# A change to a kernel

A Trainium2 kernel in raw Bass. Each change is traced through the code before it is run; then its result is given, and at the end why.

## The inputs

From the reference program:

~~~python
kernel_name = 'mk_xattn_ffn_d1_seqx_r2_4f4bd9'
~~~

The reference program's inputs, by name, type and shape:

~~~text
x: float32 [8, 512, 2048]
ctx_4096: float32 [8, 512, 2048]
L0_ffn_A_w: float32 [512, 2048]
L0_ffn_B_w: float32 [2048, 512]
L0_ffn_Wq_w: float32 [16, 2048]
L0_ffn_keys: float32 [64, 16]
~~~

## The kernel

This version passes the check below. Parts that the changes do not touch are left out, as marked.

~~~python
from contextlib import ExitStack
import numpy as np
import concourse.bass as bass
from concourse import mybir
F32 = mybir.dt.float32
F32R = mybir.dt.float32r
ALU = mybir.AluOpType
ACT = mybir.ActivationFunctionType
B, L, D = 8, 512, 2048
P = 128
CH = 512
GPB = D // CH
GROUPS = B * GPB
LT = L // P
CT = CH // P
TOPK = 12
NEG = -3.0e38
EPS = 1e-5
NFFN, EXPERTS, RANK, RDIM, TOPE = 512, 64, 8, 16, 16
SCALING = 2.0
TOKENS = B * L
TT = TOKENS // P
KD = D // P
KN = NFFN // P
PARTS = 8
RING = 4
ROWS = np.concatenate([np.arange(P), 511 - np.arange(P), 255 - np.arange(P), 256 + np.arange(P)])
LAST_ROW = P
def transform_tables():
# ... lines 30 to 92 left out
    for half, n in enumerate((p, 255 - p)):
# ... lines 94 to 101 left out
    return {
        "fwd": cat(fwd), "lags": cat(lags), "wts": cat(wts), "back": cat(back), "ones": cat([ones]),
        "ident": np.eye(P, dtype=np.float32),
    }
def build_program(nc, x, ctx, a_w, b_w, wq_w, keys, tables, out):
    with ExitStack() as st:
        place = [st]
        def sb(name, shape, dt=F32):
            return place[0].enter_context(nc.sbuf_tensor(name, shape, dt))
        def under(name, shape):
            with nc.sbuf_tensor(name, shape, F32) as buf:
                return buf
        def ps(name, shape):
# ... lines 115 to 121 stand in the diff
        rstd2, shift2 = sb("rstd2", [P, TT]), sb("shift2", [P, TT])
        early = ExitStack()
        place[0] = early
        xfs, v_cyc, v_neg = [None, None], [None, None], [None, None]
        xfs[0], half_fold, stat_in = sb("xf0", [P, 4, CH]), sb("half_fold", [P, 4, CH]), sb("stat_in", [P, LT, CH])
        xfs[1], vf = sb("xf1", [P, 4, CH]), sb("vf", [P, 4, CH])
        fwd, v_last = sb("fwd", [P, 13, P]), sb("v_last", [P, CH])
        v_cyc[0], v_neg[0] = sb("v_cyc0", [P, 6, CH]), sb("v_neg0", [P, 6, CH])
        p_f, lags = sb("p_f", [P, 4, CH]), sb("lags", [P, L])
        sb("apart", [P, CH])
        e, pick = sb("e", [P, CT, L]), sb("pick", [P, CT, L])
        v_neg[1], v_cyc[1] = sb("v_neg1", [P, 6, CH]), sb("v_cyc1", [P, 6, CH])
        w_sb, w_cyc = sb("w_sb", [P, LT, CH]), sb("w_cyc", [P, 4, CH])
        wts = sb("wts", [P, 12, P])
        sb("apart2", [P, 20, P])
        prod = sb("prod", [P, 2, 4, CH])
        r_f, back = sb("r_f", [P, 8, CH]), sb("back", [P, 12, P])
# ... lines 139 to 148 left out
        rows = [sb(f"rows{n}", [P, D]) for n in range(2)]
        xin, cin = sb("xin", [P, D // 2]), sb("cin", [P, D // 2])
# ... lines 151 to 153 left out
        xn, xt = sb("xn", [P, D]), sb("xt", [P, 2, KD, P], F32R)
# ... lines 155 to 169 left out
        start_loaded = [sem(f"start_loaded{n}") for n in range(GPB)]
        tables_loaded, fwd_loaded, x0_half = sem("tables_loaded"), sem("fwd_loaded"), sem("x0_half")
        stat_loaded, stat_used = sem("stat_loaded"), sem("stat_used")
        stat_summed, near_done, var_step = sem("stat_summed"), sem("near_done"), sem("var_step")
        norm_step, root_done, norm_ready = sem("norm_step"), sem("root_done"), sem("norm_ready")
        consts_set, squares_summed = sem("consts_set"), sem("squares_summed")
        x_loaded = [sem(f"x_loaded{n}") for n in range(2)]
        v_loaded, last_loaded, normed = sem("v_loaded"), sem("last_loaded"), sem("normed")
        v1_loaded = sem("v1_loaded")
        x_half, x_ready, v_half, v_ready = sem("x_half"), sem("x_ready"), sem("v_half"), sem("v_ready")
        evac_ready, evac_act, evac_dve, minus_done = sem("evac_ready"), sem("evac_act"), sem("evac_dve"), sem("minus_done")
# ... lines 181 to 186 stand in the diff
        topk_step = [sem(f"topk_step{t}") for t in range(CT)]
        exp_done, inv_done, picked = sem("exp_done"), sem("inv_done"), sem("picked")
        weighted, w_folded, first_folded = sem("weighted"), sem("w_folded"), sem("first_folded")
        even_copied, att_done, stored = sem("even_copied"), sem("att_done"), sem("stored")
        rows_loaded = [[sem(f"rows_loaded{n}_{h}") for h in range(2)] for n in range(RING)]
        small_loaded, xin_loaded, out_stored = sem("small_loaded"), sem("xin_loaded"), sem("out_stored")
        cin_loaded, c_added = sem("cin_loaded"), sem("c_added")
        part_loaded = [sem(f"part_loaded{n}") for n in range(PARTS)]
        part_hi, part_lo, pool_low = sem("part_hi"), sem("part_lo"), sem("pool_low")
        x2_added, stat2_step, root2_done, norm2_ready = (
            sem("x2_added"), sem("stat2_step"), sem("root2_done"), sem("norm2_ready"))
        xn_ready, tp_ready = sem("xn_ready"), sem("tp_ready")
        tp_hi, tp_lo, tp_full = sem("tp_hi"), sem("tp_lo"), sem("tp_full")
        q_ready, q_copied, sc_ready, sc_copied = sem("q_ready"), sem("q_copied"), sem("sc_ready"), sem("sc_copied")
        route_step, gate_exp, gate_step, gate_ready = (
            sem("route_step"), sem("gate_exp"), sem("gate_step"), sem("gate_ready"))
        z_ready, zg_ready, zt_ready, zt_hi_done, zt_lo_done = (
            sem("z_ready"), sem("zg_ready"), sem("zt_ready"), sem("zt_hi_done"), sem("zt_lo_done"))
        out_ready, out_taken = sem("out_ready"), sem("out_taken")
# ... lines 206 to 208 left out
        x_halves = x.rearrange("b l d -> (b l) d").rearrange("(h p) d -> h p d", p=P // 2)
        out_quarters, out_eighths = (out.rearrange("b l d -> (b l) d").rearrange("(h p) d -> h p d", p=P // n) for n in (4, 8))
        out_halves = out.rearrange("b l d -> (b l) d").rearrange("(h p) d -> h p d", p=P // 2)
        def at_tile(arr, t, pieces=2):
            return arr[bass.ds(pieces * t, pieces)].rearrange("h p d -> (h p) d")
# ... lines 214 to 224 left out
        def is_step(i, n):
            return isinstance(i, int) and i == n
# ... lines 227 to 261 left out
                body(k, r, i < GROUPS, i >= 1, i + 1 < GROUPS, k + 2 < B)
        def part_of(n, a, b):
            if n < 4:
# ... lines 265 to 270 stand in the diff
            return 16 * (k + j // RING + 1)
        def tp_at(t, q):
            return 4 * t + q
# ... lines 274 to 281 left out
        def later_tile(u):
            return not (isinstance(u, int) and u + 2 >= TT)
# ... lines 284 to 295 left out
        def _(sp):
# ... lines 297 to 317 left out
            sp.dma_start(ident[:], tables["ident"]).then_inc(tables_loaded, 16)
            sp.dma_start(wts[:].rearrange("p n m -> p (n m)"), tables["wts"]).then_inc(tables_loaded, 16)
            sp.dma_start(back[:].rearrange("p n m -> p (n m)"), tables["back"]).then_inc(tables_loaded, 16)
            def body(k, r, a, b, f, s):
# ... lines 322 to 341 left out
                        load_stat(g // GPB - 1, g % GPB, stat_in[:], stat_loaded)
                if is_step(i, GROUPS - 1):
# ... lines 344 to 350 stand in the diff
            def load_part(n):
                sp.dma_start(part_of(n, a_in, b_in), a_w[n] if n < 4 else b_w[n - 4]).then_inc(part_loaded[n], 16)
# ... lines 353 to 366 stand in the diff
                sp.dma_start(to[:, HALVES[h]], rows[r][:, HALVES[h]]).then_inc(out_stored, 16)
            def last_group(i):
# ... lines 369 to 373 left out
                load_others(0, 0, 0)
# ... lines 375 to 383 left out
                load_others(0, 0, 1)
                sp.wait_ge(prod_ready, prod_w(i, 3) + 1)
# ... lines 386 to 396 stand in the diff
                sp.wait_ge(pair_ready, pair_w(i, 3) + 1)
# ... lines 398 to 407 stand in the diff
            def tile_step(u, k, r, a, b, f):
                if later_tile(u) and not (isinstance(u, int) and u < 2):
                    sp.wait_ge(out_stored, 16 * (2 * u - 2))
                    load_rows(k, 3 + r, 1)
                if later_tile(u) and b:
                    load_others(k, 3 + r, 1)
                if later_tile(u + 1):
                    load_others(k, 4 + r, 0)
# ... lines 416 to 424 left out
            sp.wait_ge(out_stored, 2 * 16 * TT)
        @block.tensor
        def _(pe):
# ... lines 428 to 431 left out
            def turn_tile(t, q):
                if q == 0:
                    pe.wait_ge(xn_ready, t + 1)
                n = tp_at(t, q)
                if is_step(t, 0):
                    if q >= 2:
                        pe.wait_ge(tp_lo, n - 1)
# ... lines 439 to 447 left out
            def queries(t, q):
# ... lines 449 to 454 left out
                pe.wait_ge(tp_full, tp_at(t, q) + 1)
# ... lines 456 to 460 left out
            def body(k, r, a, b, f, s):
                i = 4 * k + 3 + r
                v = att_sb if is_step(i, 1) else vf
                def ctx_cyclic():
                    pe.wait_ge(v_ready, i + 1)
                    for n, fold in enumerate((0, 3, 2, 1)):
                        if n < 2:
                            if not is_step(i, 0):
                                pe.wait_ge(picked, CT * (i - 1) + n + 1)
# ... lines 470 to 485 left out
                def ctx_negacyclic(blocks):
                    for n in blocks:
# ... lines 488 to 492 left out
                        first, second = (3, 1) if n % 2 == 0 else (0, 2)
                        nc.tensor.matmul(evac_ps[n % 2][:], fwd[:, t, :], v[:, first, :], start=True, stop=False)
                        nc.tensor.matmul(evac_ps[n % 2][:], fwd[:, t + 1, :], v[:, second, :], start=False, stop=True).then_inc(evac_ready, 1)
                def turn_last():
                    pe.wait_ge(picked, CT * (GROUPS - 1) + 2)
# ... lines 498 to 500 left out
                    for l in (1, 3, 0, 2):
                        if l == 0:
                            pe.wait_ge(picked, CT * GROUPS)
# ... lines 504 to 533 left out
                def first_corr():
# ... lines 535 to 538 left out
                    for t in (0, 1):
                        if not is_step(i, 0):
                            pe.wait_ge(picked, CT * (i - 1) + 3 + t)
# ... lines 542 to 544 left out
                    for t in (0, 1):
                        lag_share(t, 2)
                        lag_share(t, 3).then_inc(lag_ready, 1)
                def second_corr():
                    for t in (2, 3):
# ... lines 550 to 552 left out
                        lag_share(t, 1).then_inc(lag_ready, 1)
# ... lines 554 to 641 left out
            def tile_step(u, k, r, a, b, f):
# ... lines 643 to 648 left out
                elif a and not is_step(u, 1):
                    for q in range(4):
                        queries(u, q)
                    pe.wait_ge(tp_lo, tp_at(u, 3) + 1)
                def turn_z():
                    pe.wait_ge(zg_ready, u)
                    for m in range(KN):
                        last = nc.tensor.transpose(zt_ps[:, m, :], zg[:, m * P:(m + 1) * P], ident[:])
# ... lines 657 to 659 left out
                if a:
                    if not (is_step(u, 0) or is_step(u, 1)):
                        pe.wait_ge(tp_hi, tp_at(u, 3) + 1)
                    if is_step(u, 2):
                        pe.wait_ge(out_taken, out_at(0, 1) + 1)
                    for kt in range(KD):
# ... lines 666 to 672 stand in the diff
                            for q in range(4):
                                queries(1, q)
                            pe.wait_ge(tp_lo, tp_at(1, 3) + 1)
                            turn_z()
                        if is_step(u, 0) and kt % 4 == 0:
                            pe.wait_ge(part_hi, kt // 4 + 1)
                            pe.wait_ge(part_lo, kt // 4 + 1)
                        if is_step(u, 0) and kt == 4:
                            score_experts()
                        last = split_mm(z_bank(u)[:], xt[:, 0, kt, :], xt[:, 1, kt, :], a_hi[:, kt, :], a_lo[:, kt, :],
                                        kt == 0, kt == KD - 1)
                        if is_step(u, 0) and kt in (3, 7, 11):
# ... lines 685 to 714 left out
        def _(dve):
            held = [0]
            def hold(sem_, value):
                dve.wait_ge(sem_, value)
                nc.vector.memset(pace[:, held[0] % 32:held[0] % 32 + 1], 0.0)
                held[0] += 1
# ... lines 721 to 725 left out
            def means(m):
                for j in range(LT):
                    nc.vector.bn_aggr(norm_x[0][:, j, :], bn_x[:, j, :, :].rearrange("p g s -> p (g s)")).then_inc(norm_step, 1)
            def later_sums(m):
                dve.wait_ge(stat_used, LT * (GPB * m + 1))
                dve.wait_ge(norm_ready, NORM_OPS * m)
                nc.vector.tensor_reduce(norm_x[0][:, :, 0], sum_x[:], mybir.AxisListType.X, ALU.add).then_inc(norm_step, 1)
                nc.vector.tensor_reduce(total_x[:, 0, :], square_x[:], mybir.AxisListType.X, ALU.add).then_inc(squares_summed, 1)
            def first_normalizers():
# ... lines 735 to 738 left out
                nc.vector.tensor_tensor(near, near, root, ALU.mult).then_inc(norm_ready, 1)
                dve.wait_ge(norm_ready, 1)
                nc.vector.tensor_tensor(near, near, root, ALU.mult).then_inc(norm_ready, 1)
                dve.wait_ge(norm_ready, 2)
                nc.vector.scalar_tensor_tensor(rstd[:], near, 1.5, root, ALU.add, ALU.mult).then_inc(norm_ready, 2)
                dve.wait_ge(norm_ready, 4)
                nc.vector.tensor_tensor(shift[:], mv[:, :, 0], rstd[:], ALU.mult).then_inc(norm_ready, 1)
            def first_fold():
                xf = xfs[0]
                for n in range(2):
                    dve.wait_ge(normed, 2 * n + 2)
                    nc.vector.tensor_tensor(half_fold[:, n, :], xf[:, 2 * n, :], xf[:, 2 * n + 1, :], ALU.add)
                    nc.vector.tensor_tensor(half_fold[:, 2 + n, :], xf[:, 2 * n, :], xf[:, 2 * n + 1, :], ALU.subtract).then_inc(x_half if n else x0_half, 1)
# ... lines 752 to 754 left out
                nc.vector.tensor_tensor(xf[:, 2:4, :], half_fold[:, 0:4:2, :], half_fold[:, 1:4:2, :], ALU.subtract).then_inc(x_ready, 1)
            def invert(m):
                dve.wait_ge(root_done, 3 * m + 3)
                nc.vector.reciprocal(norm_x[1][:, :, 1], norm_x[1][:, :, 1]).then_inc(norm_step, 1)
            nc.vector.memset(pace[:], 0.0)
            for q, buf in enumerate((e[:], pick[:], p_f[:], r_f[:, 4:8, :])):
                dve.wait_ge(start_loaded[q], 16)
                statistics(buf, q, 0 if q == GPB - 1 else None)
            hold(stat_used, LT)
            means(0)
            invert(0)
            first_normalizers()
# ... lines 767 to 772 stand in the diff
                                        ALU.subtract).then_inc(part_lo, 1)
            def tile_low(t, q):
                dve.wait_ge(tp_hi, tp_at(t, q) + 1)
                part = slice(4 * q, 4 * q + 4)
                nc.vector.tensor_tensor(xt[:, 1, part, :], tp_ps[bank_of(t, q)][:], xt[:, 0, part, :].bitcast(F32),
                                        ALU.subtract).then_inc(tp_lo, 1)
            def half_statistics(t, slot, h):
                dve.wait_ge(x2_added, 2 * t + h + 1)
                for q in (2 * h, 2 * h + 1):
# ... lines 782 to 803 stand in the diff
                def products(idx, pair, vs, cos_plus=0.0, sin_plus=0.0):
                    c_ps, s_ps = (pair_ps[:, 2 * pair + part, :].unsqueeze(1).broadcast_to((P, 2, CH)) for part in range(2))
                    slot = prod[:, pair, :, :]
                    if not (isinstance(idx, int) and idx < 2):
                        dve.wait_ge(add_done, idx - 1)
                    if cos_plus:
                        nc.vector.scalar_tensor_tensor(slot[:, 0:2, :], c_ps, cos_plus, vs[:, 0:2, :], ALU.add, ALU.mult)
                    else:
                        nc.vector.tensor_tensor(slot[:, 0:2, :], c_ps, vs[:, 0:2, :], ALU.mult)
                    if sin_plus:
                        op = nc.vector.scalar_tensor_tensor(slot[:, 2:4, :], s_ps, sin_plus, vs[:, 1:3, :], ALU.add, ALU.mult)
# ... lines 815 to 817 left out
                def evac_sin(n, i=i, cur=cur):
# ... lines 819 to 823 left out
                    nc.vector.scalar_tensor_tensor(v_neg[cur][:, 3 * n + 1, :], v_last[:], ones[:, n:n + 1], evac_ps[1][:],
                                                   ALU.mult, ALU.add).then_inc(evac_dve, 1)
                def add_constant():
# ... lines 827 to 829 left out
                    nc.vector.tensor_tensor(dc, dc, lag_ps[0][0:1, :], ALU.add).then_inc(dc_ready, 1)
                def cosine_sums(tiles):
                    for second in (0, 1):
                        for t in tiles:
# ... lines 834 to 836 left out
                            if not second:
                                dve.wait_ge(cos_copied, CT * i + t + 1)
# ... lines 839 to 843 left out
                def half_sums(tiles, stages):
                    for second in stages:
                        for t in tiles:
                            high = lag_ps[t % 2][:].rearrange("p (h s n) -> p h s n", s=2, n=P)[:, :, 0, :]
                            low, total = (e[:, t, h * 2 * P:(h + 1) * 2 * P].rearrange("p (h n) -> p h n", n=P) for h in (1, 0))
                            if not second:
                                dve.wait_ge(low_copied, CT * i + t + 1)
# ... lines 851 to 884 left out
                def pick_weights(t):
                    dve.wait_ge(topk_step[t], topk_at(i, 5))
                    nc.vector.scalar_tensor_tensor(e[:, t, :], left_in(t), NEG, e[:, t, :],
                                                   ALU.is_equal, ALU.mult).then_inc(picked, 1)
# ... lines 889 to 953 left out
                    sums_of((0, 1))
                if b:
# ... lines 956 to 962 stand in the diff
                            dve.wait_ge(evac_act, 6 * i)
                            dve.wait_ge(evac_dve, 2 * i)
# ... lines 965 to 978 left out
                def add_att():
                    dve.wait_ge(even_copied, i)
                    dve.wait_ge(pair_ready, pair_out(i, 1) + 1)
                    nc.vector.tensor_tensor(att_sb[:, 0:2, :], att_sb[:, 2:4, :], pair_ps[:, 2:4, :], ALU.add)
                    nc.vector.tensor_tensor(att_sb[:, 2:4, :], att_sb[:, 2:4, :], pair_ps[:, 2:4, :], ALU.subtract).then_inc(att_done, 1)
                if last_step:
                    part_low(0)
                    tile_low(0, 0)
                    tile_low(0, 1)
# ... lines 988 to 999 stand in the diff
                    if woven:
                        topk(1, 2)
# ... lines 1002 to 1038 left out
            def tile_step(u, k, r, a, b, f):
                def route():
# ... lines 1041 to 1045 left out
                    nc.vector.tensor_scalar(best_neg[:], best[:, 0:1], -1.0, None, ALU.mult).then_inc(route_step, 1)
# ... lines 1047 to 1051 left out
                def gate_z():
# ... lines 1053 to 1056 left out
                    nc.vector.tensor_scalar(gate[:], rest[:], NEG, gate_inv[:], ALU.is_equal, ALU.mult).then_inc(gate_step, 1)
                    dve.wait_ge(gate_step, 2 * u + 2)
                    nc.vector.tensor_tensor(gate[:], gate[:], score_exp[:], ALU.mult).then_inc(gate_ready, 1)
# ... lines 1060 to 1063 left out
                    nc.vector.tensor_tensor(zg[:].rearrange("p (e r) -> p e r", r=RANK),
                                            z_bank(u)[:].rearrange("p (e r) -> p e r", r=RANK),
                                            gate[:].unsqueeze(2).broadcast_to((P, EXPERTS, RANK)), ALU.mult).then_inc(zg_ready, 1)
                def add_out(q):
                    cols = slice(q * 512, (q + 1) * 512)
                    dve.wait_ge(out_ready, out_at(u - 1, q) + 1)
                    nc.vector.scalar_tensor_tensor(rows[r][:, cols], out_bank_of(u, q)[:], SCALING, rows[r][:, cols],
                                                   ALU.mult, ALU.add).then_inc(out_taken, 1)
                def zt_low():
                    dve.wait_ge(zt_hi_done, u)
# ... lines 1074 to 1094 stand in the diff
                    add_out(1)
                    tile_low(2, 2)
                    tile_low(2, 3)
                    half_statistics(3, 3, 0)
                    add_out(2)
# ... lines 1100 to 1106 stand in the diff
                    route()
                if f:
                    tile_low(u + 1, 0)
                    tile_low(u + 1, 1)
# ... lines 1111 to 1113 left out
                if f:
                    tile_low(u + 1, 2)
                if later_tile(u):
                    half_statistics(u + 2, (r + 3) % RING, 0)
                add_out(1)
                if f:
                    tile_low(u + 1, 3)
                if later_tile(u):
                    half_statistics(u + 2, (r + 3) % RING, 1)
                    tile_mean(u + 2)
# ... lines 1124 to 1130 stand in the diff
            def norm(k, r, off, tiles, src=None):
                for j in tiles:
                    t = slice(j, j + 1)
                    part = xfs[(3 + r + off) % 2][:, j, :]
                    nc.scalar.activation(part, part if src is None else src[:, j, :], ACT.Identity, bias=shift[:, t], scale=rstd[:, t]).then_inc(normed, 1)
# ... lines 1136 to 1139 left out
            def row_sums(g):
# ... lines 1141 to 1146 left out
                if g % GPB == 0:
                    act.wait_ge(stat_summed, LT * (g + 1 - GPB))
                    nc.scalar.activation(near_mean[:], sum_x[:, :, 0], ACT.Copy, scale=-float(GPB)).then_inc(near_done, 1)
# ... lines 1150 to 1155 left out
            def root(m):
                mv, y = norm_x
                act.wait_ge(norm_step, NORM_STEPS * m + LT)
                nc.scalar.activation(y[:, :, 0], mv[:, :, 1], ACT.Identity, bias=consts[:, 0:1], scale=-0.5).then_inc(root_done, 1)
                nc.scalar.activation(mv[:, :, 0], mv[:, :, 0], ACT.Copy, scale=-1.0).then_inc(root_done, 1)
                act.wait_ge(root_done, 3 * m + 1)
                nc.scalar.activation(y[:, :, 1], y[:, :, 0], ACT.Sqrt, scale=-2.0).then_inc(root_done, 1)
            def part_high(n):
                act.wait_ge(part_loaded[n], 16)
                nc.scalar.activation(part_of(n, a_hi, b_hi), part_of(n, a_in, b_in), ACT.Copy).then_inc(part_hi, 1)
            def tile_high(t, q):
                n = tp_at(t, q)
                act.wait_ge(tp_ready, n + 1)
                nc.scalar.activation(xt_full[:, q, :, :], tp_ps[bank_of(t, q)][:], ACT.Copy).then_inc(tp_full, 1)
                act.wait_ge(tp_full, n + 1)
                nc.scalar.activation(xt[:, 0, 4 * q:4 * q + 4, :], xt_full[:, q, :, :], ACT.Copy).then_inc(tp_hi, 1)
# ... lines 1172 to 1178 stand in the diff
                                     scale=rstd2[:, col]).then_inc(xn_ready, 1)
            act.wait_ge(consts_set, 3)
            nc.scalar.activation(inv_sum[:, 0:1], consts[:, 1:2], ACT.Sqrt)
            root(0)
            act.wait_ge(norm_ready, NORM_OPS)
            norm(-1, 1, 0, range(LT), e)
            def body(k, r, a, b, f, s):
# ... lines 1186 to 1190 left out
                def minus(dst, src, n):
                    act.wait_ge(evac_act, n)
                    nc.scalar.activation(dst, src, ACT.Copy, scale=-1.0).then_inc(minus_done, 1)
# ... lines 1194 to 1198 left out
                def weigh(g, t):
                    act.wait_ge(inv_done, CT * g + t + 1)
                    act.wait_ge(picked, CT * g + t + 1)
                    nc.scalar.activation(e[:, t, :], e[:, t, :], ACT.Copy, scale=inv_sum[:, t:t + 1]).then_inc(weighted, 1)
                def edges(g, tiles):
                    for t in tiles:
                        act.wait_ge(weighted, CT * g + t + 1)
                        first, second, third, fourth = (e[:, t, n * P:n * P + 1] for n in range(4))
                        nc.scalar.activation(third, third, ACT.Identity, bias=first, scale=-1.0).then_inc(edges_done, 1)
                        nc.scalar.activation(pick[:, t, P:P + 1], second, ACT.Identity, bias=fourth).then_inc(edges_done, 1)
                        nc.scalar.activation(pick[:, t, 3 * P:3 * P + 1], fourth, ACT.Identity, bias=second, scale=-1.0).then_inc(edges_done, 1)
                def lag_copies(tiles):
                    for t in tiles:
                        act.wait_ge(lag_ready, CT * i + t + 1)
# ... lines 1213 to 1218 left out
                def big_exp(g, t):
                    act.wait_ge(topk_step[t], topk_at(g, 2))
                    nc.scalar.activation(e[:, t, :], e[:, t, :], ACT.Exp, bias=neg_max[:, t:t + 1]).then_inc(exp_done, 1)
# ... lines 1222 to 1256 left out
                if a:
# ... lines 1258 to 1262 left out
                    if not is_step(i, 0):
                        act.wait_ge(picked, CT * (i - 1) + 3)
                    nc.scalar.activation(lag_ps[0][0:1, :], v_last[0:1, :], ACT.Copy, scale=float(L)).then_inc(dc_scaled, 1)
# ... lines 1266 to 1285 left out
                if is_step(i, GROUPS):
                    act.wait_ge(prod_ready, prod_w(i - 1, 3) + 1)
                    part_high(0)
# ... lines 1289 to 1294 stand in the diff
                    part_high(3)
                    act.wait_ge(prod_ready, prod_w(i, 1) + 1)
                    norm_tile(0, 0)
# ... lines 1298 to 1325 left out
                    for q in range(3):
                        tile_high(0, q)
                if b and not is_step(i, GROUPS - 1):
# ... lines 1329 to 1334 stand in the diff
                    act.wait_ge(q_ready, 4 * u + 4)
                    if b:
                        act.wait_ge(sc_ready, u)
                    nc.scalar.activation(q_sb[:], sc_ps[:, 0:P], ACT.Copy).then_inc(q_copied, 1)
                def zt_high():
                    act.wait_ge(zt_ready, u)
                    if not is_step(u, 1):
                        act.wait_ge(out_ready, out_at(u - 2, 3) + 1)
                    nc.scalar.activation(zt_hi[:], zt_ps[:], ACT.Copy).then_inc(zt_hi_done, 1)
                def exponentials():
# ... lines 1345 to 1347 left out
                    nc.scalar.activation(score_exp[:], scores[:], ACT.Exp, bias=best_neg[:]).then_inc(gate_exp, 1)
                    act.wait_ge(route_step, 5 * u + 4)
                    nc.scalar.activation(best_exp[:], best[:], ACT.Exp, bias=best_neg[:], accum_out=gate_sum[:]).then_inc(gate_exp, 1)
# ... lines 1351 to 1361 stand in the diff
                            act.wait_ge(z_part, q + 1)
                        else:
                            act.wait_ge(z_ready, 1)
# ... lines 1365 to 1379 stand in the diff
                        norm_tile(u + 1, (r + 2) % RING)
                    zt_high()
# ... lines 1382 to 1390 left out
                if later_tile(u):
# ... lines 1392 to 1394 left out
        def _(pool):
# ... lines 1396 to 1403 left out
            def middle_fold_x(g):
                xf = xfs[g % 2]
                nc.gpsimd.tensor_tensor(half_fold[:, 2:4, :], xf[:, 0:4:2, :], xf[:, 1:4:2, :], ALU.subtract).then_inc(x_half, 1)
            def end_fold_x(g):
# ... lines 1408 to 1410 left out
                nc.gpsimd.tensor_tensor(xf[:, 2:4, :], half_fold[:, 0:4:2, :], half_fold[:, 1:4:2, :], ALU.subtract).then_inc(x_ready, 1)
# ... lines 1412 to 1415 left out
            def middle_fold_v(g):
                nc.gpsimd.tensor_tensor(half_fold[:, 2:4, :], vf[:, 0:4:2, :], vf[:, 1:4:2, :], ALU.subtract).then_inc(v_half, 1)
# ... lines 1418 to 1420 left out
            def end_fold_v(g):
                nc.gpsimd.tensor_tensor(vf[:, 2:4, :], half_fold[:, 0:4:2, :], half_fold[:, 1:4:2, :], ALU.subtract).then_inc(v_ready, 1)
            def add_products(idx, slot, dst):
                pool.wait_ge(prod_ready, idx + 1)
                nc.gpsimd.tensor_tensor(dst, prod[:, slot, 0:2, :], prod[:, slot, 2:4, :], ALU.add).then_inc(add_done, 1)
            def fold_w(g, t):
                pool.wait_ge(weighted, CT * g + t + 1)
# ... lines 1428 to 1430 left out
                nc.gpsimd.tensor_tensor(sums, up, down, ALU.add).then_inc(folded_of(g, t), 1)
                nc.gpsimd.tensor_tensor(rests, up, down, ALU.subtract).then_inc(folded_of(g, t), 1)
            def fold_edges(g, t):
                both, folded = slice(t, t + 2), folded_of(g, t)
                pool.wait_ge(edges_done, W_EDGES * (CT * g + t + 2))
                near, far, rest = pick[:, both, 0:L:2 * P], pick[:, both, P:L:2 * P], e[:, both, 2 * P::-2 * P]
                nc.gpsimd.tensor_tensor(near, far, rest, ALU.add).then_inc(folded, 1)
                nc.gpsimd.tensor_tensor(far, far, rest, ALU.subtract).then_inc(folded, 1)
            def variance(m):
# ... lines 1440 to 1443 left out
                nc.gpsimd.tensor_tensor(off, mean, near_mean[:], ALU.add).then_inc(var_step, 1)
                pool.wait_ge(squares_summed, m - 1)
                pool.wait_ge(var_step, done + 1)
                nc.gpsimd.tensor_tensor(squares, squares, consts[:, 1 + LT:1 + 2 * LT], ALU.mult).then_inc(var_step, 1)
                nc.gpsimd.tensor_tensor(off_square, off, off, ALU.mult).then_inc(var_step, 1)
                pool.wait_ge(var_step, done + 3)
                nc.gpsimd.tensor_tensor(var, squares, off_square, ALU.subtract).then_inc(norm_step, LT - 1)
            def normalizers(m):
                mv, y = norm_x
# ... lines 1453 to 1455 left out
                nc.gpsimd.tensor_tensor(near, near, root, ALU.mult).then_inc(norm_ready, 1)
                pool.wait_ge(norm_ready, ready + 1)
                nc.gpsimd.tensor_tensor(near, near, root, ALU.mult).then_inc(norm_ready, 1)
                pool.wait_ge(norm_ready, ready + 2)
                nc.gpsimd.tensor_tensor(near, near, consts[:, 1:1 + LT], ALU.add).then_inc(norm_ready, 1)
                pool.wait_ge(norm_ready, ready + 3)
# ... lines 1462 to 1479 stand in the diff
            pool.wait_ge(v_loaded, 16)
            first = prod[:, 1, :, :]
            nc.gpsimd.tensor_tensor(first[:, 0:2, :], vf[:, 0:4:2, :], vf[:, 1:4:2, :], ALU.add)
            nc.gpsimd.tensor_tensor(first[:, 2:4, :], vf[:, 0:4:2, :], vf[:, 1:4:2, :], ALU.subtract).then_inc(v_half, 1)
            pool.wait_ge(v_half, 1)
            nc.gpsimd.tensor_tensor(vf[:, 0:2, :], first[:, 0:4:2, :], first[:, 1:4:2, :], ALU.add)
            nc.gpsimd.tensor_tensor(vf[:, 2:4, :], first[:, 0:4:2, :], first[:, 1:4:2, :], ALU.subtract).then_inc(v_ready, 1)
            second = r_f[:, 4:8, :]
            pool.wait_ge(x_ready, 1)
            pool.wait_ge(v1_loaded, 16)
            nc.gpsimd.tensor_tensor(second[:, 0:2, :], att_sb[:, 0:4:2, :], att_sb[:, 1:4:2, :], ALU.add)
            nc.gpsimd.tensor_tensor(second[:, 2:4, :], att_sb[:, 0:4:2, :], att_sb[:, 1:4:2, :], ALU.subtract).then_inc(v_half, 1)
            def body(k, r, a, b, f, s):
# ... lines 1493 to 1496 left out
                if f and b:
                    begin_fold_x(i + 1)
                    if not is_step(i, 1):
# ... lines 1500 to 1505 stand in the diff
                    for t in (2, 3):
                        fold_w(i - 1, t)
                    fold_edges(i - 1, 2)
# ... lines 1509 to 1515 stand in the diff
                    for n in range(2):
                        add_products(prod_x(i, n), n, p_f[:, 2 * n:2 * n + 2, :])
                if is_step(i, 0):
# ... lines 1519 to 1522 left out
                    nc.gpsimd.tensor_tensor(att_sb[:, 0:2, :], second[:, 0:4:2, :], second[:, 1:4:2, :], ALU.add)
                    nc.gpsimd.tensor_tensor(att_sb[:, 2:4, :], second[:, 0:4:2, :], second[:, 1:4:2, :], ALU.subtract).then_inc(v_ready, 1)
                if is_step(i, GROUPS - 1):
                    add_half(0, 0, 0, 0)
# ... lines 1527 to 1531 left out
                if b:
                    if not is_step(i, 1):
                        pool.wait_ge(pair_ready, pair_out(i - 1, 1) + 1)
                    for n in range(4):
                        blk = W_BLOCKS[n]
# ... lines 1537 to 1542 stand in the diff
                            pool.wait_ge(normed, LT * (i + 2))
                            normalizers(k + 2)
# ... lines 1545 to 1559 stand in the diff
                    nc.gpsimd.tensor_tensor(part_of(6, a_lo, b_lo), part_of(6, a_in, b_in), part_of(6, a_hi, b_hi).bitcast(F32),
                                            ALU.subtract).then_inc(pool_low, 1)
            each_tile(pool, tile_step)
# ... lines 1563 to 1595 left out
~~~

## The check

Each version is built for the chip and then run in the instruction-level simulator with its race detector on. The run must end, and the outputs must be finite and agree with the reference within bounds. A version can fail by a data race, a semaphore race, a deadlock, NaN or inf, wrong values, a read of memory that it has not written, or a refusal by the build. The simulator fills memory that was never written with NaN and refuses most reads of bytes that still belong to an earlier tile.

## Change 1, to the kernel above

~~~diff
--- before.py
+++ after.py
@@ -115,7 +115,7 @@
             return place[0].enter_context(nc.psum_tensor(name, shape, F32))
         def sem(name):
             return st.enter_context(nc.semaphore(name))
-        ident, pace = sb("ident", [P, P]), sb("pace", [P, 32])
+        ident, pace, one_half = sb("ident", [P, P]), sb("pace", [P, 32]), sb("one_half", [P, 1])
         sum_x, square_x = sb("sum_x", [P, LT, GPB]), sb("square_x", [P, LT, GPB])
         total_x, near_mean = sb("total_x", [P, 3, LT]), sb("near_mean", [P, LT])
         bn_x, norm_x = sb("bn_x", [P, LT, GPB, 6]), [sb(f"norm_x{n}", [P, LT, 2]) for n in range(2)]
@@ -181,6 +181,8 @@
         dc_scaled, dc_ready, dc_put = sem("dc_scaled"), sem("dc_ready"), sem("dc_put")
         w_copied, cyc_folded, edges_done = sem("w_copied"), sem("cyc_folded"), sem("edges_done")
         last_copied, z_part = sem("last_copied"), sem("z_part")
+        half_set, norm2_step = sem("half_set"), sem("norm2_step")
+        cin2_loaded, xin2_loaded = sem("cin2_loaded"), sem("xin2_loaded")
         pair_ready, prod_ready, add_done = sem("pair_ready"), sem("prod_ready"), sem("add_done")
         lag_ready, cos_copied, lag_folded, low_copied, corr_summed = (
             sem("lag_ready"), sem("cos_copied"), sem("lag_folded"), sem("low_copied"), sem("corr_summed"))
@@ -265,6 +267,7 @@
                 return a[:, 4 * n:4 * n + 4, :].rearrange("p m c -> p (m c)")
             return b[:, n - 4, :, :].rearrange("p m c -> p (m c)")
         HALVES = (slice(0, D // 2), slice(D // 2, D))
+        cin2, xin2 = (p_f[:, 2 * n:2 * n + 2, :].rearrange("p t c -> p (t c)") for n in range(2))
         def partner(j):
             return j - j % RING + (j % RING ^ 1)
         def tile_count(k, j):
@@ -344,7 +347,6 @@
                     last_group(i)
                 if is_step(i, GROUPS):
                     last_step(i)
-                    load_others(0, 2, 1)
                 if b:
                     sp.wait_ge(att_done, i)
                     sp.dma_start(at_group(att_t, k, r, -1), att_sb[:]).then_inc(stored, 16)
@@ -353,14 +355,19 @@
             def load_rows(k, j, h):
                 slot = j % RING
                 sp.dma_start(rows[slot][:, HALVES[h]], at_tile(out_halves, RING * k + j)[:, HALVES[h]]).then_inc(rows_loaded[slot][h], 16)
-            def load_others(k, j, h):
+            def load_partner(k, j, h):
                 t = RING * k + j
                 if not (is_step(t, 0) and h == 0):
-                    sp.wait_ge(c_added, 2 * t + h)
+                    sp.wait_ge(c_added, 3 if is_step(t, 2) and h == 0 else 2 * t + h)
                 sp.dma_start(cin[:], at_tile(out_halves, RING * k + partner(j))[:, HALVES[h]]).then_inc(cin_loaded, 16)
+            def load_input(k, j, h):
+                t = RING * k + j
                 if not (is_step(t, 0) and h == 0):
-                    sp.wait_ge(x2_added, 2 * t + h)
+                    sp.wait_ge(x2_added, 3 if is_step(t, 2) and h == 0 else 2 * t + h)
                 sp.dma_start(xin[:], at_tile(x_halves, t)[:, HALVES[h]]).then_inc(xin_loaded, 16)
+            def load_others(k, j, h):
+                load_partner(k, j, h)
+                load_input(k, j, h)
             def store_half(u, r, h):
                 sp.wait_ge(out_taken, out_at(u - 1, 2 * h + 1) + 1)
                 to = at_tile(out_eighths, u - 1, 8) if h == 0 else at_tile(out_quarters, u - 1, 4)
@@ -386,11 +393,14 @@
                 sp.wait_ge(dc_put, i)
                 load_part(3)
                 load_others(0, 1, 0)
+                sp.wait_ge(lag_ready, CT * GROUPS)
+                sp.dma_start(cin2, at_tile(out_halves, partner(1))[:, HALVES[1]]).then_inc(cin2_loaded, 16)
+                sp.dma_start(xin2, at_tile(x_halves, 1)[:, HALVES[1]]).then_inc(xin2_loaded, 16)
             def last_step(i):
                 sp.wait_ge(evac_ready, evac_wt(i, 3) + 1)
                 for h in range(2):
                     load_rows(0, 2, h)
-                load_others(0, 1, 1)
+                load_others(0, 2, 0)
                 sp.wait_ge(prod_ready, prod_w(i, 1) + 1)
                 for h in range(2):
                     load_rows(0, 3, h)
@@ -398,10 +408,11 @@
                 sp.dma_start(wq[:].rearrange("p m r -> p (m r)"), wq_w).then_inc(small_loaded, 16)
                 sp.dma_start(keys4[:], keys).then_inc(small_loaded, 16)
                 load_part(4)
-                load_others(0, 2, 0)
+                load_partner(0, 2, 1)
                 sp.wait_ge(add_done, prod_w(i, 3) + 1)
                 load_part(5)
                 load_part(6)
+                load_input(0, 2, 1)
                 sp.wait_ge(pair_ready, pair_out(i, 1) + 1)
                 load_part(7)
             steps(body)
@@ -666,7 +677,7 @@
                         if (is_step(u, 0) or is_step(u, 1)) and kt % 4 == 0:
                             pe.wait_ge(tp_hi, tp_at(u, kt // 4) + 1)
                             pe.wait_ge(tp_lo, tp_at(u, kt // 4) + 1)
-                        if is_step(u, 0) and kt == 12:
+                        if is_step(u, 0) and kt == 8:
                             for q in range(4):
                                 turn_tile(1, q)
                         if is_step(u, 1) and kt == 8:
@@ -767,6 +778,7 @@
             first_fold()
             mean2, root2, near2 = norm_x[0][:, 0, :], norm_x[1][:, 0, 0:1], norm_x[1][:, 0, 1:2]
             bn_x2 = bn_x[:, 0, :, :]
+            half2, minus2 = norm_x[1][:, 1, 0:1], norm_x[1][:, 1, 1:2]
             def part_low(n):
                 dve.wait_ge(part_hi, n + 1)
                 nc.vector.tensor_tensor(part_of(n, a_lo, b_lo), part_of(n, a_in, b_in), part_of(n, a_hi, b_hi).bitcast(F32),
@@ -782,22 +794,16 @@
                     nc.vector.bn_stats(bn_x2[:, q, :], rows[slot][:, q * 512:(q + 1) * 512]).then_inc(stat2_step, 1)
             def tile_mean(t):
                 hold(stat2_step, 9 * t + 4)
+                if not is_step(t, 0):
+                    dve.wait_ge(norm2_ready, 2 * t)
                 nc.vector.bn_aggr(mean2, bn_x2.rearrange("p g s -> p (g s)")).then_inc(stat2_step, 1)
                 dve.wait_ge(stat2_step, 9 * t + 5)
                 nc.vector.tensor_scalar(root2, mean2[:, 1:2], EPS, None, ALU.add).then_inc(stat2_step, 1)
-            def tile_normalizer(t):
-                col = bass.ds(t, 1)
+                nc.vector.tensor_scalar(half2, mean2[:, 1:2], EPS, -0.5, ALU.add, ALU.mult).then_inc(stat2_step, 1)
+                nc.vector.tensor_scalar(minus2, mean2[:, 0:1], -1.0, None, ALU.mult).then_inc(stat2_step, 1)
+            def invert_root(t):
                 dve.wait_ge(root2_done, t + 1)
                 nc.vector.reciprocal(near2, near2).then_inc(stat2_step, 1)
-                dve.wait_ge(stat2_step, 9 * t + 7)
-                nc.vector.tensor_tensor(root2, root2, near2, ALU.mult).then_inc(stat2_step, 1)
-                dve.wait_ge(stat2_step, 9 * t + 8)
-                nc.vector.scalar_tensor_tensor(root2, root2, -0.5, near2, ALU.mult, ALU.mult).then_inc(stat2_step, 1)
-                dve.wait_ge(stat2_step, 9 * t + 9)
-                nc.vector.scalar_tensor_tensor(rstd2[:, col], root2, 1.5, near2, ALU.add, ALU.mult).then_inc(norm2_ready, 1)
-                dve.wait_ge(norm2_ready, 2 * t + 1)
-                nc.vector.scalar_tensor_tensor(shift2[:, col], mean2[:, 0:1], -1.0, rstd2[:, col],
-                                               ALU.mult, ALU.mult).then_inc(norm2_ready, 1)
             def body(k, r, a, b, f, s):
                 i = 4 * k + 3 + r
                 cur, before = (r + 1) % 2, r % 2
@@ -956,7 +962,7 @@
                     for n in range(4):
                         blk = W_BLOCKS[n]
                         if last_step and n == 1:
-                            tile_normalizer(0)
+                            invert_root(0)
                         dve.wait_ge(pair_ready, pair_w(i, n) + 1)
                         if n == 0:
                             dve.wait_ge(minus_done, 4 * i)
@@ -988,12 +994,12 @@
                     part_low(1)
                     tile_low(0, 2)
                     half_statistics(1, 1, 0)
-                    part_low(2)
-                    tile_low(0, 3)
                     half_statistics(1, 1, 1)
                     tile_mean(1)
+                    part_low(2)
+                    invert_root(1)
+                    tile_low(0, 3)
                     add_att()
-                    tile_normalizer(1)
                     part_low(3)
                     return
                 if a:
@@ -1074,21 +1080,22 @@
                     nc.vector.tensor_tensor(zt_lo[:], zt_ps[:], zt_hi[:].bitcast(F32), ALU.subtract).then_inc(zt_lo_done, 1)
                 if is_step(u, 0):
                     route()
-                    for q in range(4):
+                    for q in range(3):
                         tile_low(1, q)
+                    part_low(4)
+                    tile_low(1, 3)
+                    part_low(5)
                     gate_z()
                     half_statistics(2, 2, 0)
                     half_statistics(2, 2, 1)
                     tile_mean(2)
-                    tile_normalizer(2)
-                    part_low(4)
+                    invert_root(2)
                     return
                 if is_step(u, 1):
                     zt_low()
-                    part_low(5)
+                    part_low(7)
                     route()
                     add_out(0)
-                    part_low(7)
                     tile_low(2, 0)
                     tile_low(2, 1)
                     gate_z()
@@ -1100,7 +1107,7 @@
                     half_statistics(3, 3, 1)
                     tile_mean(3)
                     add_out(3)
-                    tile_normalizer(3)
+                    invert_root(3)
                     return
                 zt_low()
                 if a:
@@ -1124,7 +1131,7 @@
                 add_out(2)
                 add_out(3)
                 if later_tile(u):
-                    tile_normalizer(u + 2)
+                    invert_root(u + 2)
             each_tile(dve, tile_step)
         @block.scalar
         def _(act):
@@ -1172,7 +1179,22 @@
             def tile_root(t):
                 act.wait_ge(stat2_step, 9 * t + 6)
                 nc.scalar.activation(norm_x[1][:, 0, 1:2], norm_x[1][:, 0, 0:1], ACT.Sqrt).then_inc(root2_done, 1)
+            def tile_scale(t):
+                near2, half2, minus2 = norm_x[1][:, 0, 1:2], norm_x[1][:, 1, 0:1], norm_x[1][:, 1, 1:2]
+                square2, factor2 = norm_x[1][:, 2, 0:1], norm_x[1][:, 2, 1:2]
+                col = bass.ds(t, 1)
+                if is_step(t, 0):
+                    act.wait_ge(half_set, 1)
+                act.wait_ge(stat2_step, 9 * t + 9)
+                nc.scalar.activation(square2, near2, ACT.Identity, scale=near2).then_inc(norm2_step, 1)
+                act.wait_ge(norm2_step, 2 * t + 1)
+                nc.scalar.activation(factor2, square2, ACT.Identity, bias=one_half[:], scale=half2).then_inc(norm2_step, 1)
+                act.wait_ge(norm2_step, 2 * t + 2)
+                nc.scalar.activation(rstd2[:, col], near2, ACT.Identity, scale=factor2).then_inc(norm2_ready, 1)
+                act.wait_ge(norm2_ready, 2 * t + 1)
+                nc.scalar.activation(shift2[:, col], minus2, ACT.Identity, scale=rstd2[:, col]).then_inc(norm2_ready, 1)
             def norm_tile(t, slot):
+                tile_scale(t)
                 act.wait_ge(norm2_ready, 2 * t + 2)
                 col = bass.ds(t, 1)
                 nc.scalar.activation(xn[:], rows[slot][:], ACT.Identity, bias=shift2[:, col],
@@ -1289,6 +1311,7 @@
                     part_high(1)
                     tile_root(0)
                     act.wait_ge(lag_ready, CT * GROUPS)
+                    act.wait_ge(x2_added, 4)
                     part_high(2)
                     act.wait_ge(first_folded, W_FOLDS // 2)
                     act.wait_ge(w_folded, W_FOLDS * GROUPS - W_FOLDS // 2)
@@ -1329,6 +1352,7 @@
                     copy_even()
                 if is_step(i, GROUPS):
                     tile_high(0, 3)
+                    tile_root(1)
             steps(body)
             def tile_step(u, k, r, a, b, f):
                 def copy_queries():
@@ -1351,11 +1375,13 @@
                 if a:
                     copy_queries()
                 if is_step(u, 0):
+                    norm_tile(1, 1)
                     act.wait_ge(pair_ready, pair_out(GROUPS, 1) + 1)
-                    tile_root(1)
-                    norm_tile(1, 1)
+                    part_high(4)
                     for q in range(4):
                         n = tp_at(1, q)
+                        if q == 3:
+                            part_high(5)
                         act.wait_ge(tp_ready, n + 1)
                         nc.scalar.activation(xt_full[:, q, :, :], tp_ps[q][:], ACT.Copy).then_inc(tp_full, 1)
                         if q < 3:
@@ -1365,15 +1391,13 @@
                         act.wait_ge(tp_full, n + 1)
                         nc.scalar.activation(xt[:, 0, 4 * q:4 * q + 4, :], xt_full[:, q, :, :], ACT.Copy).then_inc(tp_hi, 1)
                     exponentials()
-                    part_high(4)
+                    part_high(6)
                     tile_root(2)
-                    part_high(5)
                     return
                 if is_step(u, 1):
+                    zt_high()
                     norm_tile(2, 2)
-                    zt_high()
                     act.wait_ge(stored, 16 * GROUPS)
-                    part_high(6)
                     part_high(7)
                 else:
                     if f:
@@ -1462,18 +1486,34 @@
                 nc.gpsimd.tensor_tensor(rstd[:], near, root, ALU.mult).then_inc(norm_ready, 1)
                 pool.wait_ge(norm_ready, ready + 4)
                 nc.gpsimd.tensor_tensor(shift[:], mv[:, :, 0], rstd[:], ALU.mult).then_inc(norm_ready, 1)
-            def add_half(t, k, j, h):
+            def loads_at(t, h):
+                return 16 * (2 * t + h + 1) if isinstance(t, int) and t < 2 else 16 * (2 * t + h)
+            def add_partner(t, k, j, h):
                 slot = j % RING
                 half = rows[slot][:, HALVES[h]]
-                first, second, op = (half, cin[:], ALU.add if slot in (0, 3) else ALU.subtract)
+                second = is_step(t, 1) and h == 1
+                first, other, op = (half, cin2 if second else cin[:], ALU.add if slot in (0, 3) else ALU.subtract)
                 if slot == 1:
-                    first, second = second, first
+                    first, other = other, first
                 pool.wait_ge(rows_loaded[slot][h], tile_count(k, j))
-                pool.wait_ge(cin_loaded, 16 * (2 * t + h + 1))
-                nc.gpsimd.tensor_tensor(half, first, second, op).then_inc(c_added, 1)
-                pool.wait_ge(xin_loaded, 16 * (2 * t + h + 1))
+                if second:
+                    pool.wait_ge(cin2_loaded, 16)
+                else:
+                    pool.wait_ge(cin_loaded, loads_at(t, h))
+                nc.gpsimd.tensor_tensor(half, first, other, op).then_inc(c_added, 1)
+            def add_input(t, k, j, h):
+                half = rows[j % RING][:, HALVES[h]]
+                second = is_step(t, 1) and h == 1
+                if second:
+                    pool.wait_ge(xin2_loaded, 16)
+                else:
+                    pool.wait_ge(xin_loaded, loads_at(t, h))
                 pool.wait_ge(c_added, 2 * t + h + 1)
-                nc.gpsimd.tensor_tensor(half, xin[:], half, ALU.add).then_inc(x2_added, 1)
+                nc.gpsimd.tensor_tensor(half, xin2 if second else xin[:], half, ALU.add).then_inc(x2_added, 1)
+            def add_half(t, k, j, h):
+                add_partner(t, k, j, h)
+                add_input(t, k, j, h)
+            nc.gpsimd.memset(one_half[:], 1.5).then_inc(half_set, 1)
             nc.gpsimd.memset(consts[:, 0:1], -0.5 * EPS).then_inc(consts_set, 1)
             nc.gpsimd.memset(consts[:, 1:1 + LT], 1.5).then_inc(consts_set, 1)
             nc.gpsimd.memset(consts[:, 1 + LT:1 + 2 * LT], 1.0 / D).then_inc(consts_set, 1)
@@ -1500,6 +1540,8 @@
                         middle_fold_x(i + 1)
                 if b:
                     fold_edges(i - 1, 0)
+                if is_step(i, GROUPS):
+                    add_partner(1, 0, 1, 0)
                 if s and r == 3 and k + 2 > 1:
                     variance(k + 2)
                 if b:
@@ -1509,7 +1551,8 @@
                 if is_step(i, 1):
                     middle_fold_x(2)
                 if is_step(i, GROUPS):
-                    add_half(1, 0, 1, 0)
+                    add_input(1, 0, 1, 0)
+                    add_half(1, 0, 1, 1)
                 if a:
                     if not is_step(i, 0):
                         pool.wait_ge(lag_ready, CT * i)
@@ -1537,6 +1580,8 @@
                         add_products(prod_w(i, n), n % 2, r_f[:, 2 * blk:2 * blk + 2, :])
                         if n == 0 and f:
                             middle_fold_v(i + 1)
+                        if n == 0 and is_step(i, GROUPS):
+                            add_partner(2, 0, 2, 0)
                         if n == 2 and f:
                             third_fold_v(i + 1)
                         if n == 0 and s and r == 3:
@@ -1545,15 +1590,14 @@
                 if is_step(i, GROUPS - 1):
                     add_half(0, 0, 0, 1)
                 if is_step(i, GROUPS):
-                    add_half(1, 0, 1, 1)
+                    add_input(2, 0, 2, 0)
+                    add_half(2, 0, 2, 1)
                 if f and not is_step(i, 0):
                     end_fold_v(i + 1)
             steps(body)
             def tile_step(u, k, r, a, b, f):
-                if later_tile(u):
+                if later_tile(u) and not is_step(u, 0):
                     for h in range(2):
-                        if is_step(u, 1) and h == 1:
-                            pool.wait_ge(norm2_ready, 2 * 2 + 2)
                         add_half(u + 2, k, 3 + r, h)
                 if is_step(u, 1):
                     pool.wait_ge(part_hi, 7)
~~~

### Trace

1. Hunks in order.
- Adds `one_half` [P,1], semaphores `half_set`, `norm2_step`, `cin2_loaded`, `xin2_loaded`, and views `cin2`/`xin2` on the two halves of `p_f`.
- SP: `load_others` is split into partner and input; tile 1 half 1 goes to the views; tile 2 is loaded in `last_step`; the old `load_others(0, 2, 1)` goes.
- PE: `turn_tile(1, q)` moves from kt 12 to kt 8 of u=0.
- DVE: `tile_mean` gains `half2`/`minus2`; `tile_normalizer` becomes `invert_root`; part and tile lows are reordered.
- ACT: `tile_scale` is new; `part_high(2)` gains an `x2_added` wait; `tile_root(1)` and `norm_tile(1, 1)` move up; `part_high(4..6)` move up; u=1 puts `zt_high` first.
- Pool: `add_half` is split, tiles 1 and 2 are added in step GROUPS, and the `norm2_ready` wait at u=1 goes.

2. `stat2_step` per tile: four `bn_stats`, aggr 5, root2 6, half2 7, minus2 8, reciprocal 9. The stride stays 9. ACT waits 9t+6 for the root and 9t+9 for the scale, so for t=1 these are 15 and 18. Both thresholds match.

3. Is the formula kept? near·(1.5 + half2·near²) with half2 = -0.5(var+EPS), and shift = -mean·rstd. Both equal the old results. `norm_x[1]` is [P,4,2], so rows 1 and 2 exist. `one_half` is written by Pool's memset to 1.5 and `half_set` is awaited at t=0. Per-partition pointer scale and bias are what the Trainium skill's ScalarE page allows. No NaN source appears.

4. Can `tile_mean(t+1)` overwrite `half2` or `minus2` under ACT? `dve.wait_ge(norm2_ready, 2 * t)` stands before its `bn_aggr`; for t=1 it needs 2, the shift of tile 0. `norm_tile(0, 0)` precedes `tile_high(0, q)` on ACT, and DVE has already passed `tile_low(0, 2)`, so there is no cycle. For t=2 the value 4 comes from `norm_tile(1, 1)`. In later trips `norm_tile(u+1)` supplies 2(u+2). That wait also covers `root2`; ACT's own `near2` write follows it through 9t+6.

5. Load counts. `cin_loaded`: t0 gives 16 and 32, t1h0 48, t2h0 64, t2h1 80. `loads_at(1,0)`=48, (2,0)=64, (2,1)=80, (3,0)=96. The reuse wait before t2h0 is `c_added` 3, which is `add_partner(1,0,1,0)`; before t2h1 it is 5, and before t3h0 it is 6. `x2_added` runs the same way. Each load is issued only after the former count was consumed, so the partial DMA increments of two loads cannot mix. `cin2` and `xin2` have semaphores of their own.

6. `p_f` as a landing place: its PE reads end with `lag_share`, and SP waits `lag_ready, CT * GROUPS`=64 before both DMAs. Step GROUPS has no `a`, so no products go to `p_f`. Each view is 2·512=1024 columns, equal to D//2. The new `x2_added` 4 holds back `part_high(2)` until Pool has read both views.

7. Does the `x2_added` wait make a cycle? Pool reaches 4 after the folds of tiles 2 and 3; ACT already awaits those folds directly after `part_high(2)`, so their inputs are issued before it. SP's DMAs need `lag_ready` 64 from step 15's correlation. Pool's `add_partner(2,0)` then needs SP's tile-2 load, which needs `c_added` and `x2_added` 3, both earlier on Pool. SP's `load_input(0,2,1)` follows `add_done` of product 3, and Pool performs that before `add_input(2,0)`. No cycle is seen.

8. u=0 on DVE and ACT: `part_low(4)` waits `part_hi` 5, which ACT gives before its q loop. `tile_low(1,3)` waits `tp_hi` 8, after `part_high(5)`. `invert_root(2)` waits for `tile_root(2)`, which follows `part_high(6)`. At u=1 `part_low(7)` waits 8, and ACT reaches it after `zt_high` and `norm_tile(2,2)`, whose `stat2_step` 27 came in u=0. This closes without a hang.

9. `part_high(6)` formerly stood behind `act.wait_ge(stored, 16 * GROUPS)`; now only part 7 does. Whether `b_hi` part 6 lies on `att_sb` depends on left-out allocations. This stays open.

10. The PE move. At kt 8 the printed waits before the turning are `tp_hi`/`tp_lo` of quarter 2, that is tp_lo ≥ 3; `part_lo` 3 is awaited after it. Then `turn_tile(1, q)` waits `xn_ready` 2. At kt 12 PE had waited tp_lo ≥ 4, and kt 8's turn also lost whatever the old `xn_ready` implied.

11. What does `xn_ready` 2 now imply on DVE? It needs `norm_tile(1,1)`, hence `stat2_step` 18, hence `invert_root(1)`. New DVE order: `part_low(2)`, `invert_root(1)`, `tile_low(0, 3)`, `add_att()`, `part_low(3)`. Formerly `tile_low(0, 3)` and `add_att()` preceded `tile_normalizer(1)`, so `xn_ready` 2 covered both. Now neither is covered.

12. Do those two touch banks that tile 1 writes? `tile_low(0,3)` reads one of tile 0's two turning banks: PE's `if q >= 2: pe.wait_ge(tp_lo, n - 1)` shows quarter 3 shares a bank with quarter 1. `add_att` reads `pair_ps[:, 2:4, :]`, two banks. Tile 1 turns into four banks `tp_ps[q]`. PSUM has 8 banks; z of tile 0 fills one (512 fp32) and is being accumulated, and the scores occupy another. Taking away tile 0's two, pair 2 and 3, z and the scores leaves about two undisturbed banks. Four cannot fit there, so tile 1 should meet either tile 0's turning banks or the pair banks `add_att` reads.

13. Does another printed wait order them? In `queries` the only printed wait is for `tp_full`, from ACT. Step 10's `tp_lo` is 3, not 4. `part_lo` 4, which follows `add_att`, is awaited only at kt 12. Lines 439 to 447 of `turn_tile` are left out; a wait there that covers both reads, ahead of tile 1's first quarter, would close this, and none is printed. Without one, a PE write can meet a DVE read in one bank; the Trainium skill's PSUM page says such accesses are not arbitrated and need a semaphore by bank and quadrant.

14. Removed Pool wait at u=1 (`norm2_ready` 6): `rows[3]` is guarded by `rows_loaded` and `xin`/`cin` by their own counts, so nothing printed depends on it.

15. Weighing: counts, slots and arithmetic of the new path agree. The strongest fault is the earlier turning of tile 1 together with `invert_root(1)` overtaking `tile_low(0, 3)` and `add_att()`, leaving PSUM reads unordered against PE writes. The moved `part_high(6)` would be of the same kind. The forecast is a data race, softened because the waits in `turn_tile` are partly unseen.

Verdict before the run: it fails with a data race (chance of passing: 42 in 100).

### Result

The version failed with a data race.

~~~text
PsumBankConflict: PSUM bank conflict (core 0): PE WRITE(tp1) and the earlier DVE READ(tp1) both use PSUM bank 1, partitions 0-31, and nothing orders them: the earlier instruction is DVE instruction #2692 and engine PE is only synchronized with DVE instructions through #2691.
Prior Instruction I-11255 : DVE TensorTensor wait:S[tp_hi]>=4 out=[dt.float32r@xt_set+3584:[[4096, 128], [1, 512]]] in=[dt.float32@tp1_set:[[512, 128], [1, 512]], dt.float32@xt_set+1536:[[4096, 128], [1, 512]]] op=AluOpType.subtract  update:S[tp_lo]++1
Current Instruction I-4312 :  PE Matmult out=[dt.float32@tp1_set:[[512, 128], [1, 128]]] in=[dt.float32@ident_set:[[128, 128], [1, 128]], dt.float32@xn_set+512:[[2048, 128], [1, 128]]] start_tensor_calc=True stop_tensor_calc=True is_transpose=True tile_size=(128, 128) tile_position=(0, 0) 
~~~

## Trying a fix

Steps 10 to 13 found it: DVE #2692, waiting `tp_hi` 4, is `tile_low(0, 3)` on `tp1`; PE's `xn_set+512` write is `turn_tile(1, 1)`, synchronized only through #2691. PE needs `tp_lo` 4 and, for `add_att`, `att_done` 32; waits there keep the early `invert_root(1)`.

~~~diff
--- before.py
+++ after.py
@@ -679,4 +679,6 @@
                             pe.wait_ge(tp_lo, tp_at(u, kt // 4) + 1)
                         if is_step(u, 0) and kt == 8:
+                            pe.wait_ge(tp_lo, tp_at(0, 3) + 1)
+                            pe.wait_ge(att_done, GROUPS)
                             for q in range(4):
                                 turn_tile(1, q)
~~~

`tp_lo` 4 orders the reported read before tile 1's turning, and `att_done` 32 adds the pair-bank reads. ACT issues `copy_even()` and `tile_high(0, 3)` before `tile_root(1)`, and step GROUPS supplies the pair results likely before this tile loop, so no cycle is visible. The count matches SP's `att_done` wait. The main remaining risk is a hidden overlap, especially the moved `part_high(6)` before `stored`. Chance of passing: 77 in 100.

The patched version passed the check.

The pass confirms the order for `tp1`; the patched version was not run on a chip. "PE needs" `att_done` 32 is a guess at the left-out bank layout, and no run tested that wait alone. It adds order and gives up the overlap of `add_att` with turning tile 1. Since `add_att` follows `tile_low(0, 3)`, it also makes the `tp_lo` wait redundant. "`xn_set+512` write" is false: that is the transpose's input, and the write goes to `tp1_set`.

## Why change 1 failed

Before the change two orders protected the read: PE waited for `tp_lo` 4 at kt 12, ahead of the turning, and `xn_ready` 2 followed `tile_normalizer(1)`, which stood behind the read on DVE. The deciding rule is in the Trainium skill's PSUM page: a TensorE write and a VectorE access in one bank and quadrant are not arbitrated, may raise `PSUM_COLLISION`, and give the reader wrong data. A late read would also find tile 1's values.

The trace in hindsight. Steps 10 and 11 decided it, and they hold.

Step 6, "`lag_ready, CT * GROUPS`=64", is false: GROUPS = 8·4 = 32 and CT = 4, so it is 128. Step 7, "`lag_ready` 64 from step 15's correlation", is false likewise: 128, from step 31. Neither touched the finding.

Steps 9, 12 and 13 rested on left-out lines; the message settles the `tp1` limb of 12 and 13. The patched version orders the `add_att` limb through `att_done`, so its pass does not show whether that limb was a fault. It leaves the moved `part_high(6)` as it was, and the check passed with it; the printed lines do not show whether the old place guarded anything.

To carry over. When a PE write into a PSUM bank is moved earlier, or the producer it waits on is moved ahead of that bank's last reader, check that some remaining wait covers that reader's own increment or one that is ordered after the read.
